# A change to a kernel

A Trainium2 kernel in raw Bass. Each change is traced through the code before it is run; then its result is given, and at the end why.

## The inputs

From the reference program:

~~~python
kernel_name = 'mk_vit_tower_postln_d1_tok_img768_r4_eac02f'
~~~

The reference program's inputs, by name, type and shape:

~~~text
x: float32 [16, 96, 96, 3]
L0_tok_W: float32 [768, 192]
L0_tok_b: float32 [192]
L0_attn_w_qkv: float32 [2304, 192]
L0_attn_w_out: float32 [192, 768]
L0_attn_b_out: float32 [192]
L0_attn_scale: float32 [12]
L0_ffn_Wr: float32 [192, 8]
L0_ffn_br: float32 [8]
L0_ffn_Wgu: float32 [8, 192, 384]
L0_ffn_bgu: float32 [8, 384]
L0_ffn_Wd: float32 [8, 192, 192]
L0_ffn_bd: float32 [8, 192]
~~~

## The kernel

This version passes the check below. Parts that the changes do not touch are left out, as marked.

~~~python
import math
import concourse.bass as bass
from concourse import mybir
from contextlib import ExitStack
D = 192
DA, DB = 128, 64
PD, NC = 768, 6
B, SEQ = 16, 36
T = B * SEQ
TH = T // 2
H, DH = 12, 64
NP = H // 2
E, FI = 8, 192
NPAIR = E // 2
NT = 3 * NPAIR
IMG = 3
GRP = IMG * SEQ
SIZES = [GRP] * (B // IMG) + [SEQ * (B % IMG)] * (B % IMG > 0)
OFFS = [GRP * g for g in range(len(SIZES))]
NG = len(SIZES)
NU = 2 * NG
BANK = 512
HB = 3
LN_EPS, NORM_EPS = 1e-5, 1e-8
ALPHA, LIMIT = 1.702, 7.0
GLU_LIMIT = LIMIT / (1.0 + math.exp(-ALPHA * LIMIT))
MASKED = -2.0 ** 126
C_TOKB, C_BOUT, C_SCALE, C_BR, C_BGU, C_IOTA, C_WR, C_BD = 0, 2, 4, 10, 18, 42, 50, 66
C_SMALL = C_BD + D
TD = 96
LAST_LO = 2 * NT - 2
NACT = 6
XW = T + 2 * 128
STG = 6
STGW = 768
def vit_layer(nc, xw_in, w_qkv_a, w_qkv_b, w_out, w_gu_a, w_gu_b, w_down, small, out):
    f32, f32r, bf16, u32 = mybir.dt.float32, mybir.dt.float32r, mybir.dt.bfloat16, mybir.dt.uint32
    ALU = mybir.AluOpType
    ACT = mybir.ActivationFunctionType
    X = mybir.AxisListType.X
    ctx = ExitStack()
    with ctx:
        def sb(name, shape, dt=f32):
            return ctx.enter_context(nc.sbuf_tensor(name, shape, dt))
        def sem(name):
            return ctx.enter_context(nc.semaphore(name))
        def f(ap):
            return ap.bitcast(f32)
# ... lines 49 to 59 left out
        V = reg_x[:, 0:NG * PD].rearrange("p (g n) -> p g n", g=NG)
# ... lines 61 to 72 left out
        PT = reg_p[:, 12 * GRP:24 * GRP].rearrange("p (k n) -> p k n", k=2)
# ... lines 74 to 120 left out
        ps = ctx.enter_context(nc.psum_tensor("ps", [128, 8, BANK], f32))
        def halves(bank):
            return ps[:, bank:bank + 2, 0:TH]
        def two(ap):
            return ap.rearrange("p (a n) -> p a n", a=2)
# ... lines 126 to 147 left out
        P_GU = [(6, 7), (8, 9), (11, 12), (14, 15)]
        P_WD = [10, 13, 16]
# ... lines 150 to 154 left out
        def raw_piece(k):
            return stage[:, k % STG, :]
        def arrival(k):
            return s_piece[k], 16 * len(pieces[k])
        def gu_place(s):
            return (s + 3) % NPAIR
        def piece_dst(k):
            if k < 6:
                return wqkv[:, k // 2, k % 2]
            s = [i for i in range(NPAIR) if k in P_GU[i]][0]
            return wgu[:, gu_place(s), P_GU[s].index(k)]
        def lo_done(k):
            return (s_wlod, k + 1) if k < 2 else (s_wlop, w_count(k))
        def w_count(k):
            return k - 1 + sum(1 for i in P_WD if i <= k)
        uses = [("qk", m) for m in range(10)] + [("sum", 0), ("qk", 10), ("qk", 11), ("v", 0), ("v", 1), ("sum", 1)]
        uses += [("v", g) for g in range(2, NG)]
        slot = {use: 2 * (n % 4) for n, use in enumerate(uses)}
        def slot_read(use):
            n = uses.index(use)
            if n < 4:
                return None
            kind, j = uses[n - 4]
            return {"qk": s_raw, "sum": s_root, "v": s_vev}[kind], j + 1
        def s_bank(u):
            return 2 * (u % 2)
        O_BANK, W_COL = 6, HB * GRP
        L_BANK, HT_COL, LG_COL = 7, 0, W_COL + GRP
        ACC = 4
        B_BANK = O_BANK
        def ht_bank(g):
            return O_BANK if g < 4 else L_BANK
        def wt_bank(g):
            return O_BANK if g < 3 else L_BANK
        def place(n):
            return n if n < Z0_AT else n + 1
        Z0_AT = NT + 4
        def e_bank(n):
            return 2 * (place(n) % 2)
        def z_bank(a):
            return 2 * ((Z0_AT if a == 0 else 2 * NT + 1) % 2)
        block = ctx.enter_context(nc.Block())
        @block.sync
# ... lines 198 to 214 left out
        def _(pool):
# ... lines 216 to 220 left out
            def fill(ap, base, pattern, value, n):
                pool.wait_ge(s_sel, n)
                nc.gpsimd.affine_select(out=ap, in_=ap, compare_op=ALU.not_equal, fill=value, base=base,
                                        pattern=pattern, channel_multiplier=1).then_inc(s_sel, 1)
# ... lines 225 to 234 left out
            def w_lo(k):
# ... lines 236 to 245 left out
                else:
                    dst = piece_dst(k)
                    if k >= 8:
                        pool.wait_ge(s_v, NG)
                    nc.gpsimd.tensor_tensor(dst[:, 1, :], raw, f(dst[:, 0, :]), ALU.subtract).then_inc(s_wlop, 1)
            def add_square(m):
                pool.wait_ge(s_sq, m + 1)
                if m > 7:
                    pool.wait_ge(s_ssk, m - 7)
                nc.gpsimd.tensor_tensor(ss[:, 1], ss[:, 1], sq[:, m % 3], ALU.add).then_inc(s_ssk, 1)
# ... lines 256 to 259 left out
            def k_norm(g):
                n, o = SIZES[g], OFFS[g]
                kk = qk[:, NP:2 * NP, o:o + n]
                if g == 1:
                    pool.wait_ge(s_r, 2)
                    pool.wait_ge(s_raw, 12)
                nc.gpsimd.tensor_tensor(kk, kk, rnorm[:, 1:2, o:o + n].to_broadcast([128, NP, n]),
                                        ALU.mult).then_inc(s_kn, 1)
            def probs(u):
                n = SIZES[u // 2]
                pool.wait_ge(s_rinv, u + 1)
                pp = Pr[0:n, u % 2, 0:6 * n].rearrange("p (h j) -> p h j", h=6)
                nc.gpsimd.tensor_tensor(pp, pp, rinv[0:n, u % 2, :].unsqueeze(2).to_broadcast([n, 6, n]),
                                        ALU.mult).then_inc(s_p, 1)
            def root(g, n, ve, done):
                pool.wait_ge(ve, g + 1)
                nc.gpsimd.tensor_tensor(rstd[0:n, :], var_e[0:n, :], half[0:n, :], ALU.pow).then_inc(done, 1)
            def gap_exp(g):
                n = SIZES[g]
                pool.wait_ge(s_gap, g + 1)
                nc.gpsimd.tensor_tensor(rt[0:n, 3:4], euler[0:n, :], rt[0:n, 2:3], ALU.pow).then_inc(s_egap, 1)
            def z_root(a):
                pool.wait_ge(s_zve, a + 1)
                nc.gpsimd.tensor_tensor(zrstd[0:TD, a, :], zvar[0:TD, a, :], half[0:TD, :].to_broadcast([TD, 3]),
                                        ALU.pow).then_inc(s_zrstd, 1)
            def act_lo(n):
                pool.wait_ge(s_ahi, n + 1)
                nc.gpsimd.tensor_tensor(acts[:, n % NACT, 1], act_f[:, n % 4], f(acts[:, n % NACT, 0]),
                                        ALU.subtract).then_inc(s_alo, 1)
            w_lo(6)
            w_lo(7)
            k_norm(1)
            for k in range(0, NU):
                if k >= 4 and k % 2 == 0:
                    root(k // 2 - 2, SIZES[k // 2 - 2], s_ve, s_rstd)
                probs(k)
                if k in (0, 2, 4, 6):
                    k_norm(2 + k // 2)
                if k >= 6 and k % 2 == 0:
                    gap_exp(k // 2 - 3)
                if k in (1, 3, 5):
                    w_lo(8 + k // 2)
                if k >= 7:
                    w_lo(k + 4)
            w_lo(16)
            root(4, SIZES[4], s_ve, s_rstd)
            gap_exp(3)
            act_lo(0)
            act_lo(1)
            root(5, SIZES[5], s_ve, s_rstd)
            act_lo(2)
            act_lo(3)
            gap_exp(4)
            act_lo(4)
            act_lo(5)
            gap_exp(5)
# ... lines 316 to 321 left out
        def _(act):
            def x_hi(c):
                act.wait_ge(s_x[c], 16)
                nc.scalar.activation(xw[:, c, 0, :], xs[:, c, :], ACT.Copy).then_inc(s_xhi, 1)
            def w_hi(k):
                act.wait_ge(*arrival(k))
                raw = raw_piece(k)
                if k in P_WD:
                    c = 4 * P_WD.index(k)
                    dst = wd[:, c:c + 4, 0:D]
                    raw = raw.rearrange("p (c n) -> p c n", c=4)
                else:
                    dst = piece_dst(k)[:, 0, :]
                    if k >= 8:
                        act.wait_ge(s_v, NG)
                nc.scalar.activation(dst, raw, ACT.Copy).then_inc(s_whi, 1)
            act.wait_ge(s_small, 16)
# ... lines 339 to 347 left out
            def h_bias(t):
                act.wait_ge(s_htlo, t + 1)
                act.wait_ge(s_smprep, 4)
                nc.scalar.activation(two(hb[:, t]), halves(4 + 2 * t), ACT.Identity,
                                     bias=tbo[:, t:t + 1]).then_inc(s_hb, 1)
            h_bias(0)
            h_bias(1)
            def square(m):
                act.wait_ge(s_qk, m + 1)
                if 4 <= m % NP:
                    act.wait_ge(s_ssk if m >= NP else s_ssq, m % NP - 3)
                elif m > NP:
                    act.wait_ge(s_ssq, 5)
                dst = ss[:, m // NP] if m % NP == 0 else sq[:, m % 3]
                nc.scalar.activation(two(dst), halves(slot["qk", m]), ACT.Square).then_inc(s_sq, 1)
            def root(t):
                act.wait_ge(s_fold, t + 1)
                nc.scalar.activation(two(rnorm[:, t]), halves(slot["sum", t]), ACT.Sqrt).then_inc(s_root, 1)
            def first_root(t):
                act.wait_ge(s_rec0, t + 1)
                nc.scalar.activation(rnorm[:, t, 0:GRP], rnorm[:, t, 0:GRP], ACT.Sqrt).then_inc(s_r0, 1)
            def norm_ln(t):
                act.wait_ge(s_root, t + 1)
                nc.scalar.activation(rnorm[:, t, GRP:T], rnorm[:, t, GRP:T], ACT.Ln, bias=small_eps[:, :])\
                    .then_inc(s_nln, 1)
            def norm_exp(t):
                act.wait_ge(s_nln, t + 1)
                nc.scalar.activation(rnorm[:, t, GRP:T], rnorm[:, t, GRP:T], ACT.Exp, scale=-0.5).then_inc(s_r, 1)
            def v_evac(g):
                n = SIZES[g]
                act.wait_ge(s_v, g + 1)
                act.wait_ge(s_vev, g)
                nc.scalar.activation(V[0:n, g].rearrange("p (a n) -> p a n", a=2),
                                     ps[0:n, slot["v", g]:slot["v", g] + 2, 0:PD // 2], ACT.Copy).then_inc(s_vev, 1)
# ... lines 382 to 398 left out
            def exps(u):
                n = SIZES[u // 2]
                act.wait_ge(s_sub, u + 1)
                if u >= 2:
                    act.wait_ge(s_pt, u - 1)
                b = s_bank(u)
                nc.scalar.activation(Pr[0:n, u % 2, 0:6 * n].rearrange("p (b n) -> p b n", b=2),
                                     ps[0:n, b:b + 2, 0:HB * n], ACT.Exp).then_inc(s_e, 1)
            def pt_evac(u):
                n = SIZES[u // 2]
                act.wait_ge(s_pt, u + 1)
                if u >= 2:
                    act.wait_ge(s_pv, u - 1)
                nc.scalar.activation(PT[0:n, u % 2, 0:6 * n].rearrange("p (b n) -> p b n", b=2),
                                     ps[0:n, 4:6, 0:HB * n], ACT.Copy).then_inc(s_ptev, 1)
            def o_evac(u):
                g, j = divmod(u, 2)
                n = SIZES[g]
                act.wait_ge(s_pv, u + 1)
                if g >= 2:
                    act.wait_ge(s_op, g - 1)
                nc.scalar.activation(oT[:, g % 2, 3 * j:3 * j + 3, 0:n],
                                     ps[:, O_BANK, 0:HB * n].rearrange("p (m n) -> p m n", m=3), ACT.Copy)\
                    .then_inc(s_oev, 1)
            def h1_evac(g):
                n, o = SIZES[g], OFFS[g]
                act.wait_ge(s_ht, g + 1)
                nc.scalar.activation(h1T[:, 0:2, o:o + n],
                                     ps[:, ht_bank(g), HT_COL:HT_COL + 2 * n].rearrange("p (k n) -> p k n", k=2),
                                     ACT.Copy).then_inc(s_h1hi, 1)
            def choose(g):
                n = SIZES[g]
                iota = sm[0:n, C_IOTA:C_IOTA + 8]
                act.wait_ge(s_idx, g + 1)
                if g >= 1:
                    act.wait_ge(s_w2, 2 * g)
                for j in range(2):
                    nc.scalar.activation(far[0:n, j, :], iota, ACT.Abs, bias=rt[0:n, j:j + 1], scale=-1.0)\
                        .then_inc(s_far, 1)
                act.wait_ge(s_p1, g + 1)
                nc.scalar.activation(p2[0:n, :], rt[0:n, 4:6], ACT.Copy, scale=rt[0:n, 3:4]).then_inc(s_p2, 1)
                act.wait_ge(s_far, 2 * g + 2)
                act.wait_ge(s_p2, g + 1)
                if g >= 1:
                    act.wait_ge(s_wt, g)
                for j, prob in enumerate((rt[0:n, 4:6], p2[0:n, :])):
                    nc.scalar.activation(w2[0:n, 0:64].rearrange("p (a e) -> p a e", a=2)[:, :, 8 * j:8 * j + 8],
                                         far[0:n, j:j + 1, :].to_broadcast([n, 2, 8]), ACT.Relu,
                                         bias=prob[:, 0:1], scale=prob[:, 1:2]).then_inc(s_w2, 1)
            def w2_hi(g):
                n, o = SIZES[g], OFFS[g]
                act.wait_ge(s_wt, g + 1)
                act.wait_ge(s_lgm, min(g + 2, NG))
                nc.scalar.activation(w2T[:, o:o + n], ps[:, wt_bank(g), W_COL:W_COL + n], ACT.Copy).then_inc(s_w2hi, 1)
            def expert(n):
                c = n % NT
                cg = C_BGU + 6 * (c // 3) + c % 3
                act.wait_ge(s_gm, n + 1)
                if n >= 4:
                    act.wait_ge(s_act, n - 3)
                nc.scalar.activation(glu[:, n % 4], ps[:, e_bank(n), 0:TH], ACT.Gelu_apprx_sigmoid,
                                     bias=sm[:, cg:cg + 1]).then_inc(s_glu, 1)
            def act_hi(n):
                act.wait_ge(s_act, n + 1)
                if n >= NACT:
                    act.wait_ge(s_dn, n - NACT + 1)
                nc.scalar.activation(acts[:, n % NACT, 0], act_f[:, n % 4], ACT.Copy).then_inc(s_ahi, 1)
            def z_scale(i):
                act.wait_ge(s_zrstd, 1)
                act.wait_ge(s_znb, 1)
                nc.scalar.activation(res[0:TD, i, :], zs[0:TD, i, :], ACT.Identity, bias=znb[0:TD, i:i + 1],
                                     scale=zrstd[0:TD, 0, i:i + 1]).then_inc(s_res, 1)
            def z_copy(a):
                act.wait_ge(s_dn, NT * (a + 1))
                if a == 1:
                    act.wait_ge(s_zt, 1)
                nc.scalar.activation(zT[:, 0], ps[:, ACC, 0:TH], ACT.Copy).then_inc(s_z, 1)
            def z_evac():
                act.wait_ge(s_zt, 1)
                nc.scalar.activation(zs[0:TD, 0:2, :], ps[0:TD, z_bank(0), 0:2 * D].rearrange("p (i n) -> p i n", i=2),
                                     ACT.Copy).then_inc(s_zs, 1)
                nc.scalar.activation(zs[0:TD, 2, :], ps[0:TD, z_bank(0) + 1, 0:D], ACT.Copy).then_inc(s_zs, 1)
            for k in range(0, NU):
                exps(k)
                if k >= 2:
                    o_evac(k - 2)
                if k >= 1:
                    pt_evac(k - 1)
                if k >= 5 and k % 2 == 1:
                    h1_evac(k // 2 - 2)
                if k >= 7 and k % 2 == 1:
                    choose(k // 2 - 3)
                if k >= 8 and k % 2 == 0:
                    w2_hi(k // 2 - 4)
                if k in (0, 2, 4):
                    w_hi(8 + k // 2)
                if k >= 6:
                    w_hi(k + 5)
            o_evac(10)
            pt_evac(11)
            w2_hi(2)
            expert(0)
            o_evac(11)
            expert(1)
            choose(3)
            h1_evac(4)
            act_hi(0)
            act_hi(1)
            expert(2)
            act_hi(2)
            expert(3)
            act_hi(3)
            w2_hi(3)
            expert(4)
            act_hi(4)
            h1_evac(5)
            choose(4)
            expert(5)
            act_hi(5)
            w2_hi(4)
            expert(6)
            act_hi(6)
            choose(5)
            for n in range(7, 2 * NT):
                expert(n)
                act_hi(n)
                if n == 7:
                    w2_hi(5)
                if n == NT + 3:
                    z_copy(0)
                if n == NT + 4:
                    z_evac()
                if n == 2 * NT - 2:
                    for i in range(3):
# ... lines 533 to 535 left out
        def _(dve):
            def x_lo(c):
                dve.wait_ge(s_x[c], 16)
                dve.wait_ge(s_xhi, c)
                nc.vector.tensor_tensor(xw[:, c, 1, :], xs[:, c, :], f(xw[:, c, 0, :]), ALU.subtract).then_inc(s_xlo, 1)
            def w_lo(k):
                dve.wait_ge(*arrival(k))
                dve.wait_ge(s_whi, k + 1)
                dst = piece_dst(k)
                nc.vector.tensor_tensor(dst[:, 1, :], raw_piece(k), f(dst[:, 0, :]), ALU.subtract).then_inc(s_wlod, 1)
# ... lines 546 to 573 left out
            def raw(m):
                dve.wait_ge(s_sq, m + 1)
                if m < NP:
                    nc.vector.tensor_scalar(two(qk[:, m]), halves(slot["qk", m]), inv_scale[:, m:m + 1], None,
                                            ALU.mult).then_inc(s_raw, 1)
                else:
                    nc.vector.tensor_copy(two(qk[:, m]), halves(slot["qk", m])).then_inc(s_raw, 1)
            def add_square(m):
                if m > 1:
                    dve.wait_ge(s_ssq, m - 1)
                nc.vector.tensor_tensor(ss[:, 0], ss[:, 0], sq[:, m % 3], ALU.add).then_inc(s_ssq, 1)
            def first_norm(t):
                dve.wait_ge(s_root, t + 1)
                nc.vector.tensor_scalar_add(rnorm[:, t, 0:GRP], rnorm[:, t, 0:GRP], NORM_EPS).then_inc(s_eps0, 1)
                dve.wait_ge(s_eps0, t + 1)
                nc.vector.reciprocal(rnorm[:, t, 0:GRP], rnorm[:, t, 0:GRP]).then_inc(s_rec0, 1)
# ... lines 590 to 599 left out
            def v_evac(g):
                n = SIZES[g]
                dve.wait_ge(s_v, g + 1)
                if g == NG - 1:
                    dve.wait_ge(s_vev, g)
                nc.vector.tensor_copy(V[0:n, g].rearrange("p (a n) -> p a n", a=2),
                                      ps[0:n, slot["v", g]:slot["v", g] + 2, 0:PD // 2]).then_inc(s_vev, 1)
            def first_k():
                kk = qk[:, NP:2 * NP, 0:GRP]
                dve.wait_ge(s_r0, 2)
                dve.wait_ge(s_raw, 12)
                nc.vector.tensor_tensor(kk, kk, rnorm[:, 1:2, 0:GRP].to_broadcast([128, NP, GRP]),
                                        ALU.mult).then_inc(s_kn0, 1)
# ... lines 613 to 627 left out
            def row_max(u):
                n = SIZES[u // 2]
                dve.wait_ge(s_s, u + 1)
                if u >= 2:
                    dve.wait_ge(s_sub, u - 1)
                b = s_bank(u)
                nc.vector.reduce_max(mx_r[0:n, u % 2, :].rearrange("p (b h) -> p b h", b=2),
                                     ps[0:n, b:b + 2, 0:HB * n].rearrange("p b (h j) -> p b h j", h=HB),
                                     X).then_inc(s_mx, 1)
# ... lines 637 to 645 left out
            def statistics(g, src, st_done, mv_done, ve_done):
                n = src.shape[0]
                nc.vector.bn_stats(stats[0:n, :], src).then_inc(st_done, 1)
                dve.wait_ge(st_done, g + 1)
                nc.vector.bn_aggr(mv[0:n, :], stats[0:n, :]).then_inc(mv_done, 1)
                dve.wait_ge(mv_done, g + 1)
                nc.vector.tensor_scalar_add(var_e[0:n, :], mv[0:n, 1:2], LN_EPS).then_inc(ve_done, 1)
            def ln1_stats(g):
                n = SIZES[g]
                dve.wait_ge(s_op, g + 1)
                if g >= 1:
                    dve.wait_ge(s_h1, g)
                statistics(g, ps[0:n, L_BANK, 0:D], s_st, s_mv, s_ve)
            def ln1(g):
                n = SIZES[g]
                dve.wait_ge(s_rstd, g + 1)
                if g >= 2:
                    dve.wait_ge(s_ht, g - 1)
                nc.vector.tensor_scalar(h1[0:n, g % 2, 0:D], ps[0:n, L_BANK, 0:D], mv[0:n, 0:1], rstd[0:n, 0:1],
                                        ALU.subtract, ALU.mult).then_inc(s_h1, 1)
            def h1_lo(g):
                n, o = SIZES[g], OFFS[g]
                dve.wait_ge(s_h1hi, g + 1)
                nc.vector.tensor_tensor(h1T[:, 2, o:o + n], ps[:, ht_bank(g), HT_COL:HT_COL + n], f(h1T[:, 0, o:o + n]),
                                        ALU.subtract).then_inc(s_h1lo, 1)
                nc.vector.tensor_tensor(h1T[up, 1, o:o + n], ps[up, ht_bank(g), HT_COL + n:HT_COL + 2 * n],
                                        f(h1T[up, 1, o:o + n]), ALU.subtract).then_inc(s_h1lo, 1)
            def router_top(g):
                n = SIZES[g]
                dve.wait_ge(s_lgm, g + 1)
                if g >= 1:
                    dve.wait_ge(s_w2hi, g)
                    dve.wait_ge(s_w2, 2 * g)
                nc.vector.tensor_tensor(lg[0:n, :], ps[0:n, ht_bank(g), LG_COL:LG_COL + 8], sm[0:n, C_BR:C_BR + 8],
                                        ALU.add).then_inc(s_lg, 1)
                if g >= 1:
                    w2_lo(g - 1)
                dve.wait_ge(s_lg, g + 1)
                nc.vector.max(top[0:n, :], lg[0:n, :]).then_inc(s_top, 1)
                dve.wait_ge(s_top, g + 1)
                nc.vector.tensor_scalar(rt[0:n, 2:3], top[0:n, 1:2], top[0:n, 0:1], None, ALU.subtract)\
                    .then_inc(s_gap, 1)
                nc.vector.max_index(top_i[0:n, :], top[0:n, :], lg[0:n, :]).then_inc(s_ti, 1)
                dve.wait_ge(s_ti, g + 1)
                nc.vector.tensor_copy(rt[0:n, 0:2], top_i[0:n, 0:2]).then_inc(s_idx, 1)
            def router_weights(g):
                n = SIZES[g]
                dve.wait_ge(s_egap, g + 1)
                nc.vector.tensor_scalar(rt[0:n, 6:7], rt[0:n, 3:4], 1.0, None, ALU.add).then_inc(s_rs, 1)
                nc.vector.tensor_scalar(rt[0:n, 7:8], rt[0:n, 3:4], -1.0, -1.0, ALU.mult, ALU.add).then_inc(s_rs, 1)
                dve.wait_ge(s_rs, 2 * g + 2)
                nc.vector.reciprocal(rt[0:n, 4:6], rt[0:n, 6:8]).then_inc(s_p1, 1)
            def w2_lo(g):
                n, o = SIZES[g], OFFS[g]
                dve.wait_ge(s_w2hi, g + 1)
                nc.vector.tensor_tensor(w2T[32:48, o:o + n], ps[32:48, wt_bank(g), W_COL:W_COL + n],
                                        f(w2T[32:48, o:o + n]), ALU.subtract).then_inc(s_w2lo, 1)
            def up_in(n):
                c = n % NT
                dve.wait_ge(s_um, n + 1)
                if n >= 4:
                    dve.wait_ge(s_act, n - 3)
                nc.vector.tensor_scalar(upw[:, n % 4], ps[:, e_bank(n) + 1, 0:TH], bup1[:, c:c + 1], LIMIT + 1,
                                        ALU.add, ALU.min).then_inc(s_u, 1)
            def weigh(n):
                dve.wait_ge(s_bm, n + 1)
                dve.wait_ge(s_u, n + 1)
                nc.vector.scalar_tensor_tensor(out=upw[:, n % 4], in0=upw[:, n % 4], scalar=1.0 - LIMIT,
                                               in1=ps[:, B_BANK, 0:TH], op0=ALU.max, op1=ALU.mult).then_inc(s_b, 1)
            def expert_in(n):
                up_in(n)
                weigh(n)
                expert_act(n)
            def expert_act(n):
                dve.wait_ge(s_glu, n + 1)
                dve.wait_ge(s_b, n + 1)
                if n >= 4:
                    dve.wait_ge(s_alo, min(n - 3, LAST_LO))
                nc.vector.scalar_tensor_tensor(out=act_f[:, n % 4], in0=glu[:, n % 4], scalar=GLU_LIMIT,
                                               in1=upw[:, n % 4], op0=ALU.min, op1=ALU.mult).then_inc(s_act, 1)
            def act_lo(n):
                dve.wait_ge(s_ahi, n + 1)
                nc.vector.tensor_tensor(acts[:, n % NACT, 1], act_f[:, n % 4], f(acts[:, n % NACT, 0]),
                                        ALU.subtract).then_inc(s_alod, 1)
            def z_tail(a):
                dve.wait_ge(s_dn, NT * (a + 1))
                if a == 1:
                    dve.wait_ge(s_zt, 1)
                nc.vector.tensor_copy(zT[:, 1], ps[:, ACC + 1, 0:TH]).then_inc(s_zd, 1)
            def z_tile(a, i):
                if a == 0:
                    return zs[0:TD, i, :]
                return ps[0:TD, z_bank(1) + i // 2, D * (i % 2):D * (i % 2) + D]
            def ln2_stats(a, i):
                if a == 0:
                    dve.wait_ge(s_zs, 2)
                else:
                    dve.wait_ge(s_zt, 2)
                nc.vector.bn_stats(zstats[0:TD, i, :], z_tile(a, i)).then_inc(s_zst, 1)
                dve.wait_ge(s_zst, 3 * a + i + 1)
                nc.vector.bn_aggr(zmv[0:TD, a, i, :], zstats[0:TD, i, :]).then_inc(s_zmv, 1)
            def ln2_var(a):
                dve.wait_ge(s_zmv, 3 * a + 3)
                nc.vector.tensor_scalar_add(zvar[0:TD, a, :], zmv[0:TD, a, :, 1], LN_EPS).then_inc(s_zve, 1)
            def ln2_scale(a):
                dve.wait_ge(s_zrstd, a + 1)
                dve.wait_ge(s_res, 3)
                for i in range(3):
                    nc.vector.tensor_scalar(res[0:TD, 3 * a + i, :], z_tile(a, i), zmv[0:TD, a, i, 0:1],
                                            zrstd[0:TD, a, i:i + 1], ALU.subtract, ALU.mult).then_inc(s_res, 1)
            row_max(0)
            q_norm(1)
            for k in range(0, NU):
                if k >= 4 and k % 2 == 0:
                    ln1_stats(k // 2 - 2)
                if k + 1 < NU:
                    row_max(k + 1)
                if k >= 4 and k % 2 == 0:
                    ln1(k // 2 - 2)
                if k in (1, 3, 5, 7):
                    q_norm(k // 2 + 2)
                sum_recip(k)
                if k == 0:
                    v_evac(5)
                if k >= 6 and k % 2 == 0:
                    router_top(k // 2 - 3)
                if k >= 7 and k % 2 == 1:
                    router_weights(k // 2 - 3)
                if k >= 5 and k % 2 == 1:
                    h1_lo(k // 2 - 2)
            ln1_stats(4)
            router_top(3)
            ln1(4)
            up_in(0)
            router_weights(3)
            up_in(1)
            weigh(0)
            expert_act(0)
            h1_lo(4)
            weigh(1)
            expert_act(1)
            ln1_stats(5)
            expert_in(2)
            ln1(5)
            expert_in(3)
            router_top(4)
            expert_in(4)
            router_weights(4)
            h1_lo(5)
            expert_in(5)
            router_top(5)
            expert_in(6)
            router_weights(5)
            for n in range(7, 2 * NT):
                expert_in(n)
                if n == 7:
                    w2_lo(5)
                if n == NT + 3:
                    z_tail(0)
                if NT + 6 <= n < NT + 9:
                    ln2_stats(0, n - NT - 6)
                if n == NT + 9:
                    ln2_var(0)
# ... lines 809 to 820 left out
        def _(pe):
            mm = nc.tensor.matmul
            def keep_warm(n):
                for _ in range(n):
                    mm(ps[:, 3, :], filler[:, 0:128], filler[:, :], start=True, stop=True)
# ... lines 826 to 885 left out
            def norm_sum(t):
                pe.wait_ge(s_sel, 9)
                pe.wait_ge(s_ssk if t else s_ssq, 5)
                pe.wait_ge(*slot_read(("sum", t)))
                for a in range(2):
                    last = mm(ps[:, slot["sum", t] + a, 0:TH], fold[:, :], ss[:, t, TH * a:TH * a + TH],
                              start=True, stop=True)
                last.then_inc(s_fold, 1)
            def v_proj(g):
                n, o = SIZES[g], OFFS[g]
                if g == 0:
                    pe.wait_ge(*lo_done(5))
                pe.wait_ge(*slot_read(("v", g)))
                tok = slice(o, o + n)
                for a in range(2):
                    cols = slice(PD // 2 * a, PD // 2 * (a + 1))
                    out_ap = ps[0:n, slot["v", g] + a, 0:PD // 2]
                    mm(out_ap, hT[:, 0, tok], wqkv[:, 2, 0, 0, cols], start=True, stop=False)
                    mm(out_ap, hT[:, 0, tok], wqkv[:, 2, 0, 1, cols], start=False, stop=False)
                    mm(out_ap, hT[:, 2, tok], wqkv[:, 2, 0, 0, cols], start=False, stop=False)
                    mm(out_ap, hT[:, 1, tok], wqkv[:, 2, 1, 0, cols], start=False, stop=False)
                    last = mm(out_ap, hT[:, 1, tok], wqkv[:, 2, 1, 1, cols], start=False, stop=True)
                last.then_inc(s_v, 1)
# ... lines 909 to 920 left out
            def scores(u):
                g, j = divmod(u, 2)
                n, o = SIZES[g], OFFS[g]
                b = s_bank(u)
                if u == 0:
                    pe.wait_ge(s_const, 1)
                if u < 2:
                    pe.wait_ge(s_vev, u + 3)
                else:
                    pe.wait_ge(s_e, u - 1)
                for i in range(2):
                    mm(ps[0:n, b + i, 0:HB * n], mask_l[:, 0:n],
                       mask_r[:, :].rearrange("p (h j) -> p h j", h=HB)[:, :, 0:n], start=True, stop=False,
                       skip_group_check=True)
                pe.wait_ge(s_qn, g + 1)
                if g == 0:
                    pe.wait_ge(s_kn0, 1)
                else:
                    pe.wait_ge(s_kn, g)
                for m in range(3):
                    for i in range(2):
                        r = slice(64 * i, 64 * i + 64)
                        last = mm(ps[0:n, b + i, m * n:(m + 1) * n], qk[r, 3 * j + m, o:o + n],
                                  qk[r, NP + 3 * j + m, o:o + n], start=False, stop=False, skip_group_check=True)
                last.then_inc(s_s, 1)
# ... lines 946 to 954 left out
            def p_transpose(u):
                n = SIZES[u // 2]
                if u == 0:
                    pe.wait_ge(s_vev, NG - 1)
                else:
                    pe.wait_ge(s_ptev, u)
                pe.wait_ge(s_p, u + 1)
                for i in range(2):
                    for m in range(3):
                        last = nc.tensor.transpose(ps[0:n, 4 + i, m * n:(m + 1) * n],
                                                   Pr[0:n, u % 2, (3 * i + m) * n:(3 * i + m + 1) * n], ident[0:n, 0:n])
                last.then_inc(s_pt, 1)
            def weighted(u):
                g, j = divmod(u, 2)
                n = SIZES[g]
                pe.wait_ge(s_ptev, u + 1)
                if u == 0:
                    pe.wait_ge(s_vev, NG)
                else:
                    pe.wait_ge(s_oev, u)
                if u >= 4 and u % 2 == 0:
                    pe.wait_ge(s_h1lo, u - 2)
                if u >= 7 and u % 2 == 1:
                    pe.wait_ge(s_w2lo, (u - 5) // 2)
                if u >= 5 and u % 2 == 1:
                    pe.wait_ge(s_lg, (u - 3) // 2)
                for m in range(3):
                    for i in range(2):
                        c = 128 * (3 * j + m) + 64 * i
                        last = mm(ps[64 * i:64 * i + 64, O_BANK, m * n:(m + 1) * n], V[0:n, g, c:c + 64],
                                  PT[0:n, u % 2, (3 * i + m) * n:(3 * i + m + 1) * n], start=True, stop=True)
                last.then_inc(s_pv, 1)
            def project(g):
                n, o = SIZES[g], OFFS[g]
                pe.wait_ge(s_oev, 2 * g + 2)
                if g == 0:
                    pe.wait_ge(s_wo, 16)
                    pe.wait_ge(s_hb, 2)
                else:
                    pe.wait_ge(s_h1, g)
                if g == 5:
                    pe.wait_ge(s_h1lo, 10)
                tok = slice(o, o + n)
                for m in range(NP):
                    mm(ps[0:n, L_BANK, 0:D], oT[:, g % 2, m, 0:n], wout[:, m, :], start=(m == 0), stop=False,
                       skip_group_check=True)
                mm(ps[0:n, L_BANK, 0:DA], hb[:, 0, tok], ident[:, :], start=False, stop=False, skip_group_check=True)
                mm(ps[0:n, L_BANK, DA:D], hb[:, 1, tok], ident[:, 0:DB], start=False, stop=True,
                   skip_group_check=True).then_inc(s_op, 1)
            def h1_transpose(g):
                n = SIZES[g]
                pe.wait_ge(s_oev, min(2 * g + 4, NU))
                if g >= 1:
                    pe.wait_ge(s_lg, g)
                if g >= 2:
                    pe.wait_ge(s_w2lo, g - 1)
                pe.wait_ge(s_h1, g + 1)
                nc.tensor.transpose(ps[:, ht_bank(g), HT_COL:HT_COL + n], h1[0:n, g % 2, 0:DA], ident[0:n, 0:n])
                for i in range(2):
                    last = mm(ps[64 * i:64 * i + 64, ht_bank(g), HT_COL + n:HT_COL + 2 * n], h1[0:n, g % 2, DA:D],
                              ident[0:n, 0:n], start=True, stop=True, skip_group_check=True)
                last.then_inc(s_ht, 1)
            def logits(g):
                n, o = SIZES[g], OFFS[g]
                tok = slice(o, o + n)
                pe.wait_ge(s_h1lo, 2 * (g + 1))
                pe.wait_ge(s_oev, min(2 * g + 5, NU))
                if g >= 4:
                    pe.wait_ge(s_h1, NG)
                out_ap = ps[0:n, ht_bank(g), LG_COL:LG_COL + 8]
                a_hi, a_lo, b_hi, b_lo = small_hi[:, 0:8], small_lo[:, 0:8], small_hi[:, 8:16], small_lo[:, 8:16]
                mm(out_ap, h1T[:, 0, tok], a_hi, start=True, stop=False, skip_group_check=True)
                mm(out_ap, h1T[:, 0, tok], a_lo, start=False, stop=False, skip_group_check=True)
                mm(out_ap, h1T[:, 2, tok], a_hi, start=False, stop=False, skip_group_check=True)
                mm(out_ap, h1T[:, 1, tok], b_hi, start=False, stop=False, skip_group_check=True)
                mm(out_ap, h1T[:, 1, tok], b_lo, start=False, stop=True, skip_group_check=True).then_inc(s_lgm, 1)
            def w_transpose(g):
                n = SIZES[g]
                pe.wait_ge(s_w2, 2 * g + 2)
                pe.wait_ge(s_oev, min(2 * g + 7, NU))
                pe.wait_ge(s_h1lo, 2 * min(g + 2, NG))
                if g >= 1:
                    pe.wait_ge(s_w2lo, g)
                pe.wait_ge(s_lg, g + 1)
                if g >= 3:
                    pe.wait_ge(s_h1, NG)
                nc.tensor.transpose(ps[:, wt_bank(g), W_COL:W_COL + n], w2[0:n, :], ident[0:n, 0:n]).then_inc(s_wt, 1)
            def gate_up(n):
                a, c = divmod(n, NT)
                s, k = divmod(c, 3)
                b = e_bank(n)
                if n == 0:
                    pe.wait_ge(s_e, NU)
                    pe.wait_ge(s_h1lo, 6)
                if n == NT:
                    pe.wait_ge(s_h1lo, 2 * NG)
                if a == 0 and k == 0:
                    pe.wait_ge(*lo_done(P_GU[s][1]))
                back = [q for q in range(2 * NT) if place(q) == place(n) - 2]
                if place(n) - 2 == Z0_AT:
                    pe.wait_ge(s_zs, 2)
                for u in range(2):
                    if back:
                        pe.wait_ge((s_glu, s_u)[u], back[0] + 1)
                    part = slice(384 * u + 128 * k, 384 * u + 128 * k + 128)
                    last = wide(b + u, lambda j: wgu[:, gu_place(s), 0, j, part],
                                lambda j: wgu[:, gu_place(s), 1, j, part], h1T, a)
                    last.then_inc((s_gm, s_um)[u], 1)
            def spread(n):
                a, c = divmod(n, NT)
                s, k = divmod(c, 3)
                if n == 0:
                    pe.wait_ge(s_oev, NU)
                    pe.wait_ge(s_lg, 4)
                    pe.wait_ge(s_w2lo, 3)
                else:
                    pe.wait_ge(s_b, n)
                if n == NT:
                    pe.wait_ge(s_w2lo, NG)
                first = 256 * s + (0, 128, 64)[k]
                mm(ps[:, B_BANK, 0:TH], onehot[:, first:first + 128], w2T[:, TH * a:TH * a + TH], start=True, stop=True)\
                    .then_inc(s_bm, 1)
            def expert(n):
                gate_up(n)
                spread(n)
            def residual(a):
                if a == 0:
                    pe.wait_ge(s_ptev, NU)
                    pe.wait_ge(s_w2lo, 3)
                else:
                    pe.wait_ge(s_w2lo, NG)
                    pe.wait_ge(s_z, 1)
                    pe.wait_ge(s_zd, 1)
                cols = slice(TH * a, TH * a + TH)
                mm(ps[:, ACC, 0:TH], ident_r[:, :], h1T[:, 0, cols], start=True, stop=False, skip_group_check=True)
                mm(ps[:, ACC, 0:TH], ident_r[:, :], h1T[:, 2, cols], start=False, stop=False, skip_group_check=True)
                mm(ps[:, ACC + 1, 0:TH], ident_r[:, :], h1T[:, 1, cols], start=True, stop=False, skip_group_check=True)
                for part in (bd_hi, bd_lo):
                    mm(ps[:, ACC, 0:TH], part[:, 0:DA], w2T[:, cols], start=False, stop=False, skip_group_check=True)
                    mm(ps[0:64, ACC + 1, 0:TH], part[:, DA:D], w2T[:, cols], start=False, stop=False,
                       skip_group_check=True)
            def down(n):
                a, c = divmod(n, NT)
                if a == 0 and c % 4 == 0:
                    pe.wait_ge(*lo_done(P_WD[c // 4]))
                pe.wait_ge(*((s_alo, n + 1) if n < LAST_LO else (s_alod, n + 1 - LAST_LO)))
                hi, lo = acts[:, n % NACT, 0], acts[:, n % NACT, 1]
                end = c == NT - 1
                mm(ps[:, ACC, 0:TH], wd[:, c, 0:DA], hi, start=False, stop=False, skip_group_check=True)
                mm(ps[:, ACC, 0:TH], wd[:, c, 256:384], hi, start=False, stop=False, skip_group_check=True)
                mm(ps[:, ACC, 0:TH], wd[:, c, 0:DA], lo, start=False, stop=end, skip_group_check=True)
                mm(ps[:, ACC + 1, 0:TH], wd[:, c, 128:256], hi, start=False, stop=False, skip_group_check=True)
                mm(ps[0:64, ACC + 1, 0:TH], wd[:, c, 128:192], lo, start=False, stop=end, skip_group_check=True)\
                    .then_inc(s_dn, 1)
# ... lines 1109 to 1126 left out
            for k in range(0, NU):
                subtract_max(k)
                if k + 1 < NU:
                    scores(k + 1)
                if k == 0:
                    v_proj(5)
                if k >= 2:
                    weighted(k - 2)
                if k >= 1:
                    p_transpose(k - 1)
                if k >= 8 and k % 2 == 0:
                    w_transpose(k // 2 - 4)
                if k >= 6 and k % 2 == 0:
                    logits(k // 2 - 3)
                if k >= 5 and k % 2 == 1:
                    h1_transpose(k // 2 - 2)
                if k >= 3 and k % 2 == 1:
                    project(k // 2 - 1)
            weighted(10)
            p_transpose(11)
            w_transpose(2)
            logits(3)
            gate_up(0)
            weighted(11)
            gate_up(1)
            spread(0)
            h1_transpose(4)
            spread(1)
            project(5)
            expert(2)
            residual(0)
            expert(3)
            down(0)
            w_transpose(3)
            logits(4)
            expert(4)
            down(1)
            h1_transpose(5)
            expert(5)
            down(2)
            w_transpose(4)
            logits(5)
            expert(6)
            down(3)
            expert(7)
            down(4)
            w_transpose(5)
            for n in range(8, 2 * NT):
                expert(n)
                if n == NT + 4:
                    residual(1)
                    z_tiles(0)
                if n < NT + 3:
                    down(n - 3)
                elif n > NT + 3:
                    down(n - 4)
            for n in range(2 * NT - 4, 2 * NT):
                down(n)
            z_tiles(1)
def kernel(x, L0_tok_W, L0_tok_b, L0_attn_w_qkv, L0_attn_w_out, L0_attn_b_out, L0_attn_scale, L0_ffn_Wr, L0_ffn_br,
# ... lines 1187 to 1190 left out
    def arr(a):
        return np.asarray(a)
# ... lines 1193 to 1198 left out
    def tiles(a):
        lead = a.shape[0]
        a = a.reshape(lead, NPAIR, 2, 2, FI)
        full = a[..., :DA].transpose(0, 1, 3, 2, 4).reshape(lead, NPAIR, 2, 2 * DA)
        rest = a[..., DA:].transpose(0, 1, 3, 2, 4).reshape(lead, NPAIR, 2, 2 * DB)
        return np.concatenate([full, rest], axis=3).reshape(lead, NPAIR, 6 * 128)
# ... lines 1205 to 1225 left out
    for name, a in ins.items():
        arrays[name] = np.ascontiguousarray(a)
        aps.append(nc.dram_tensor(name, a.shape, mybir.dt.float32, kind="ExternalInput").ap())
    out = nc.dram_tensor("out", (T, D), mybir.dt.float32, kind="ExternalOutput").ap()
# ... lines 1230 to 1233 left out
~~~

## The check

Each version is built for the chip and then run in the instruction-level simulator with its race detector on. The run must end, and the outputs must be finite and agree with the reference within bounds. A version can fail by a data race, a semaphore race, a deadlock, NaN or inf, wrong values, a read of memory that it has not written, or a refusal by the build. The simulator fills memory that was never written with NaN and refuses most reads of bytes that still belong to an earlier tile.

## Change 1, to the kernel above

~~~diff
--- before.py
+++ after.py
@@ -185,7 +185,7 @@
         def ht_bank(g):
             return O_BANK if g < 4 else L_BANK
         def wt_bank(g):
-            return O_BANK if g < 3 else L_BANK
+            return O_BANK if g == 2 else L_BANK
         def place(n):
             return n if n < Z0_AT else n + 1
         Z0_AT = NT + 4
@@ -305,8 +305,8 @@
             root(4, SIZES[4], s_ve, s_rstd)
             gap_exp(3)
             act_lo(0)
+            root(5, SIZES[5], s_ve, s_rstd)
             act_lo(1)
-            root(5, SIZES[5], s_ve, s_rstd)
             act_lo(2)
             act_lo(3)
             gap_exp(4)
@@ -448,7 +448,6 @@
             def w2_hi(g):
                 n, o = SIZES[g], OFFS[g]
                 act.wait_ge(s_wt, g + 1)
-                act.wait_ge(s_lgm, min(g + 2, NG))
                 nc.scalar.activation(w2T[:, o:o + n], ps[:, wt_bank(g), W_COL:W_COL + n], ACT.Copy).then_inc(s_w2hi, 1)
             def expert(n):
                 c = n % NT
@@ -480,6 +479,8 @@
                 nc.scalar.activation(zs[0:TD, 2, :], ps[0:TD, z_bank(0) + 1, 0:D], ACT.Copy).then_inc(s_zs, 1)
             for k in range(0, NU):
                 exps(k)
+                if k in (9, 11):
+                    w2_hi(k // 2 - 4)
                 if k >= 2:
                     o_evac(k - 2)
                 if k >= 1:
@@ -488,42 +489,43 @@
                     h1_evac(k // 2 - 2)
                 if k >= 7 and k % 2 == 1:
                     choose(k // 2 - 3)
-                if k >= 8 and k % 2 == 0:
-                    w2_hi(k // 2 - 4)
                 if k in (0, 2, 4):
                     w_hi(8 + k // 2)
                 if k >= 6:
                     w_hi(k + 5)
             o_evac(10)
             pt_evac(11)
-            w2_hi(2)
             expert(0)
             o_evac(11)
             expert(1)
+            w2_hi(2)
+            h1_evac(4)
             choose(3)
-            h1_evac(4)
+            expert(2)
             act_hi(0)
             act_hi(1)
-            expert(2)
+            expert(3)
             act_hi(2)
-            expert(3)
+            h1_evac(5)
+            expert(4)
             act_hi(3)
+            expert(5)
+            act_hi(4)
+            expert(6)
+            act_hi(5)
             w2_hi(3)
-            expert(4)
-            act_hi(4)
-            h1_evac(5)
             choose(4)
-            expert(5)
-            act_hi(5)
+            expert(7)
+            act_hi(6)
             w2_hi(4)
-            expert(6)
-            act_hi(6)
             choose(5)
-            for n in range(7, 2 * NT):
+            expert(8)
+            act_hi(7)
+            w2_hi(5)
+            act_hi(8)
+            for n in range(9, 2 * NT):
                 expert(n)
                 act_hi(n)
-                if n == 7:
-                    w2_hi(5)
                 if n == NT + 3:
                     z_copy(0)
                 if n == NT + 4:
@@ -673,16 +675,13 @@
             def router_top(g):
                 n = SIZES[g]
                 dve.wait_ge(s_lgm, g + 1)
-                if g >= 1:
-                    dve.wait_ge(s_w2hi, g)
-                    dve.wait_ge(s_w2, 2 * g)
                 nc.vector.tensor_tensor(lg[0:n, :], ps[0:n, ht_bank(g), LG_COL:LG_COL + 8], sm[0:n, C_BR:C_BR + 8],
                                         ALU.add).then_inc(s_lg, 1)
-                if g >= 1:
-                    w2_lo(g - 1)
                 dve.wait_ge(s_lg, g + 1)
                 nc.vector.max(top[0:n, :], lg[0:n, :]).then_inc(s_top, 1)
                 dve.wait_ge(s_top, g + 1)
+                if g >= 1:
+                    dve.wait_ge(s_w2, 2 * g)
                 nc.vector.tensor_scalar(rt[0:n, 2:3], top[0:n, 1:2], top[0:n, 0:1], None, ALU.subtract)\
                     .then_inc(s_gap, 1)
                 nc.vector.max_index(top_i[0:n, :], top[0:n, :], lg[0:n, :]).then_inc(s_ti, 1)
@@ -760,6 +759,8 @@
                     ln1_stats(k // 2 - 2)
                 if k + 1 < NU:
                     row_max(k + 1)
+                if k in (9, 11):
+                    w2_lo(k // 2 - 4)
                 if k >= 4 and k % 2 == 0:
                     ln1(k // 2 - 2)
                 if k in (1, 3, 5, 7):
@@ -779,27 +780,45 @@
             up_in(0)
             router_weights(3)
             up_in(1)
+            w2_lo(2)
+            h1_lo(4)
+            up_in(2)
             weigh(0)
             expert_act(0)
-            h1_lo(4)
+            ln1_stats(5)
             weigh(1)
             expert_act(1)
-            ln1_stats(5)
-            expert_in(2)
             ln1(5)
-            expert_in(3)
+            up_in(3)
+            weigh(2)
+            expert_act(2)
+            h1_lo(5)
+            up_in(4)
+            weigh(3)
+            expert_act(3)
             router_top(4)
-            expert_in(4)
+            up_in(5)
+            weigh(4)
+            expert_act(4)
             router_weights(4)
-            h1_lo(5)
-            expert_in(5)
+            up_in(6)
+            weigh(5)
+            expert_act(5)
+            w2_lo(3)
             router_top(5)
-            expert_in(6)
+            up_in(7)
+            weigh(6)
+            expert_act(6)
             router_weights(5)
-            for n in range(7, 2 * NT):
+            w2_lo(4)
+            up_in(8)
+            weigh(7)
+            expert_act(7)
+            w2_lo(5)
+            weigh(8)
+            expert_act(8)
+            for n in range(9, 2 * NT):
                 expert_in(n)
-                if n == 7:
-                    w2_lo(5)
                 if n == NT + 3:
                     z_tail(0)
                 if NT + 6 <= n < NT + 9:
@@ -974,8 +993,6 @@
                     pe.wait_ge(s_oev, u)
                 if u >= 4 and u % 2 == 0:
                     pe.wait_ge(s_h1lo, u - 2)
-                if u >= 7 and u % 2 == 1:
-                    pe.wait_ge(s_w2lo, (u - 5) // 2)
                 if u >= 5 and u % 2 == 1:
                     pe.wait_ge(s_lg, (u - 3) // 2)
                 for m in range(3):
@@ -992,6 +1009,8 @@
                     pe.wait_ge(s_hb, 2)
                 else:
                     pe.wait_ge(s_h1, g)
+                if g >= 3:
+                    pe.wait_ge(s_w2lo, g - 2)
                 if g == 5:
                     pe.wait_ge(s_h1lo, 10)
                 tok = slice(o, o + n)
@@ -1004,10 +1023,6 @@
             def h1_transpose(g):
                 n = SIZES[g]
                 pe.wait_ge(s_oev, min(2 * g + 4, NU))
-                if g >= 1:
-                    pe.wait_ge(s_lg, g)
-                if g >= 2:
-                    pe.wait_ge(s_w2lo, g - 1)
                 pe.wait_ge(s_h1, g + 1)
                 nc.tensor.transpose(ps[:, ht_bank(g), HT_COL:HT_COL + n], h1[0:n, g % 2, 0:DA], ident[0:n, 0:n])
                 for i in range(2):
@@ -1017,10 +1032,11 @@
             def logits(g):
                 n, o = SIZES[g], OFFS[g]
                 tok = slice(o, o + n)
-                pe.wait_ge(s_h1lo, 2 * (g + 1))
-                pe.wait_ge(s_oev, min(2 * g + 5, NU))
-                if g >= 4:
-                    pe.wait_ge(s_h1, NG)
+                pe.wait_ge(s_h1lo, 2 * (g + 1) if g < 4 else 2 * NG)
+                if g < 4:
+                    pe.wait_ge(s_oev, 2 * g + 5)
+                else:
+                    pe.wait_ge(s_lg, g)
                 out_ap = ps[0:n, ht_bank(g), LG_COL:LG_COL + 8]
                 a_hi, a_lo, b_hi, b_lo = small_hi[:, 0:8], small_lo[:, 0:8], small_hi[:, 8:16], small_lo[:, 8:16]
                 mm(out_ap, h1T[:, 0, tok], a_hi, start=True, stop=False, skip_group_check=True)
@@ -1031,13 +1047,13 @@
             def w_transpose(g):
                 n = SIZES[g]
                 pe.wait_ge(s_w2, 2 * g + 2)
-                pe.wait_ge(s_oev, min(2 * g + 7, NU))
-                pe.wait_ge(s_h1lo, 2 * min(g + 2, NG))
-                if g >= 1:
+                if g < 2:
+                    pe.wait_ge(s_h1, g + 3)
+                elif g == 2:
+                    pe.wait_ge(s_oev, NU)
+                else:
+                    pe.wait_ge(s_lg, NG)
                     pe.wait_ge(s_w2lo, g)
-                pe.wait_ge(s_lg, g + 1)
-                if g >= 3:
-                    pe.wait_ge(s_h1, NG)
                 nc.tensor.transpose(ps[:, wt_bank(g), W_COL:W_COL + n], w2[0:n, :], ident[0:n, 0:n]).then_inc(s_wt, 1)
             def gate_up(n):
                 a, c = divmod(n, NT)
@@ -1130,12 +1146,12 @@
                     scores(k + 1)
                 if k == 0:
                     v_proj(5)
+                if k in (9, 11):
+                    w_transpose(k // 2 - 4)
                 if k >= 2:
                     weighted(k - 2)
                 if k >= 1:
                     p_transpose(k - 1)
-                if k >= 8 and k % 2 == 0:
-                    w_transpose(k // 2 - 4)
                 if k >= 6 and k % 2 == 0:
                     logits(k // 2 - 3)
                 if k >= 5 and k % 2 == 1:
@@ -1144,34 +1160,43 @@
                     project(k // 2 - 1)
             weighted(10)
             p_transpose(11)
-            w_transpose(2)
             logits(3)
             gate_up(0)
             weighted(11)
             gate_up(1)
+            w_transpose(2)
+            h1_transpose(4)
+            gate_up(2)
             spread(0)
-            h1_transpose(4)
+            project(5)
             spread(1)
-            project(5)
-            expert(2)
+            gate_up(3)
+            spread(2)
             residual(0)
-            expert(3)
+            h1_transpose(5)
+            gate_up(4)
+            spread(3)
             down(0)
+            logits(4)
+            gate_up(5)
+            spread(4)
+            down(1)
+            logits(5)
+            gate_up(6)
+            spread(5)
+            down(2)
             w_transpose(3)
-            logits(4)
-            expert(4)
-            down(1)
-            h1_transpose(5)
-            expert(5)
-            down(2)
+            gate_up(7)
+            spread(6)
+            down(3)
             w_transpose(4)
-            logits(5)
-            expert(6)
-            down(3)
-            expert(7)
+            gate_up(8)
+            spread(7)
             down(4)
             w_transpose(5)
-            for n in range(8, 2 * NT):
+            spread(8)
+            down(5)
+            for n in range(9, 2 * NT):
                 expert(n)
                 if n == NT + 4:
                     residual(1)
~~~

### Trace

1. Hunks in order.
 - `wt_bank`: g==2 uses bank 6, all others bank 7, column `W_COL`=324.
 - Pool: `root(5)` moves between `act_lo(0)` and `act_lo(1)` (`s_ve`, `s_rstd`, `s_alo`).
 - ACT `w2_hi`: loses its `s_lgm` wait.
 - ACT loop: `w2_hi(0)` and `w2_hi(1)` move to k=9 and k=11.
 - ACT tail: reordered up to n=8.
 - DVE `router_top`: loses the `s_w2hi` wait and the inner `w2_lo(g-1)`; its `s_w2` wait moves after `s_top`.
 - DVE loop: `w2_lo` at k=9, 11.
 - DVE tail: reordered, with explicit `w2_lo(2..5)`.
 - PE `weighted`: loses `s_w2lo`. `project` gains `s_w2lo >= g-2` for g>=3.
 - PE `h1_transpose`: loses `s_lg` and `s_w2lo`.
 - PE `logits` and `w_transpose`: new wait sets.
 - PE loop: `w_transpose(0)` and `w_transpose(1)` at k=9 and k=11. PE tail: reordered.

2. Constants: T=576, TH=288, SIZES=[108]*5+[36], NG=6, NU=12, NT=12. Bank 7 holds `project` output 0:192, transposes of h1 for g>=4 at 0:216, w2 transposes at 324:432 and logits for g>=4 at 432:440.

3. Does `w_transpose(0)` in bank 7 meet a DVE read of LN1? At PE k=9 it follows `project(2)` (k=7) and precedes `project(3)`. It waits `pe.wait_ge(s_h1, g + 3)`, i.e. 3, so `ln1(2)` has finished reading bank 7. The next writer, `project(3)`, waits `s_w2lo >= 1`, and `w2_lo(0)` waits `s_w2hi >= 1`, so both readers are done. For g=1 the numbers are `s_h1 >= 4` and `project(4)` on `s_w2lo >= 2`. The PSUM page wants different engines kept apart by bank and quadrant; these waits do so. Closed.

4. Can k=9 stall? `w_transpose(0)` needs `s_w2 >= 2`, from `choose(0)` at ACT k=7, fed by `router_top(0)` (DVE k=6) and `router_weights(0)` (k=7). `s_h1 >= 3` comes from `ln1(2)` at DVE k=8. ACT k=9 runs `exps(9)` and then waits `s_wt >= 1`. DVE k=9 runs `row_max(10)`, whose `scores(10)` is issued before `w_transpose(0)`, and then `w2_lo(0)`. No cycle; k=11 has the same form.

5. `h1_transpose` without `s_lg`: does it overlap the DVE read of logits in bank 6? `h1_transpose(1)` follows `weighted(5)`, which waits `s_lg >= 1`; g=2 follows `weighted(7)` at `s_lg >= 2`; g=3 follows `weighted(9)` at 3. `h1_transpose(4)` is in bank 7, where `s_h1 >= 5` puts `ln1(4)` behind it. The lost `s_w2lo` covered w2 columns in bank 6 that are now in bank 7. Closed by `pe.wait_ge(s_lg, (u - 3) // 2)`.

6. `router_top(g)` now writes `lg` and `top` before its `s_w2` wait. Is there a reader left from g-1? The previous `max` was waited through `s_top`, and `max_index` through `s_ti`. The gap subtraction of g-1 reads `top`; `router_weights(g-1)` lies between and waits `s_egap >= g`, which the Pool issues after `s_gap >= g`. `rt` is written only after `s_w2 >= 2g`. Closed.

7. Bank 6 around `w_transpose(2)`: it waits `s_oev >= 12`, after `weighted(11)`, which waited `s_lg >= 4`; `logits(3)` waited `s_h1lo >= 8`. Afterwards `spread(0)` waits `s_w2lo >= 3`. Closed.

8. Tail, first part. PE: `w_transpose(2)`, `h1_transpose(4)`, `gate_up(2)`, `spread(0)`, `project(5)`. ACT: `w2_hi(2)`, `h1_evac(4)`, `choose(3)`. DVE: `w2_lo(2)`, `h1_lo(4)`, `up_in(2)`, `weigh(0)`. `project(5)` needs `s_w2lo` 3 and `s_h1lo` 10, both issued by DVE before `ln1_stats(5)`. Pool `root(5)` needs `s_ve` 6 after `act_lo(0)`, which needs `act_hi(0)`, which needs `expert_act(0)`, ahead of `ln1_stats(5)`. `ln1(5)` then gets `s_rstd` 6. This part advances.

9. Tail, middle. `h1_transpose(5)` needs `s_h1` 6; `h1_evac(5)` and `h1_lo(5)` bring `s_h1lo` to 12. `logits(4)` waits 12 and `s_lg >= 4`. DVE `router_top(4)` takes `s_lgm` 5 and makes `s_lg` 5; its `s_w2 >= 8` comes from `choose(3)`. `logits(5)` waits `s_lg >= 5` and runs. PE goes on to `gate_up(6)`, `spread(5)`, `down(2)`.

10. Then PE reaches `w_transpose(3)`. Its branch reads `pe.wait_ge(s_lg, NG)`, so it needs `s_lg` at 6. Who makes the sixth increment? `s_lg` is incremented once per `router_top`, so it is the first operation of `router_top(5)`. The DVE order is `expert_act(5)`, `w2_lo(3)`, `router_top(5)`.

11. What does `w2_lo(3)` wait for? `dve.wait_ge(s_w2hi, g + 1)` = 4. The fourth `s_w2hi` is ACT `w2_hi(3)`, behind `act.wait_ge(s_wt, g + 1)` = 4. The fourth `s_wt` is `w_transpose(3)` itself. So PE waits `s_lg` 6 from DVE, DVE waits `s_w2hi` 4 from ACT, and ACT waits `s_wt` 4 from PE. At that point the values are `s_lg`=5, `s_w2hi`=3, `s_wt`=3.

12. Can anything else break the circle? Before the change, `router_top(5)` did its `lg` add, waiting only for g=4's `s_w2hi` of 5, and `w_transpose` asked only `s_lg >= g+1`, so 4 for g=3. The new wait asks 6 while `w2_lo(3)` stands in front. Each engine's instruction stream stops at its wait, so `router_top(5)` cannot pass `w2_lo(3)`. The left-out function bodies (`subtract_max`, `sum_recip`, `z_tiles` and others) are not shown, but `s_lg` counts group logits and every printed threshold matches one increment per group. ACT's `expert(6)` and `act_hi(5)` before `w2_hi(3)` are satisfied: `gate_up(6)` precedes `w_transpose(3)`, and `expert_act(5)` needs only `spread(5)`, also ahead.

13. Remaining places, briefly: `w_transpose(4)` and `w_transpose(5)` with `s_w2lo` 4 and 5 are guarded against the earlier reads. PE's `down` order stays consecutive, since `down(5)` precedes the loop whose n=9 issues `down(6)`. Neither adds a fault.

14. Weighing: the bank accesses examined before the tail's middle are ordered by printed waits, so no race was found ahead of the stall. The three-engine circle among `w_transpose(3)`, `w2_hi(3)` and `w2_lo(3)` holds on every schedule. The forecast is that the run stops there with PE, ACT and DVE each waiting.

Verdict before the run: it deadlocks (chance of passing: 3 in 100).

### Result

The version deadlocked.

~~~text
DeadlockException: Deadlock detected!
simulate(): machine quiescent with 21 timeline(s) still parked — deadlock:
  core 0 I-1186: parked on SemWait { wait: SyncWait { sync_type: semaphore, id: 191, ant_name: Some("s_w2hi"), wait_mode: sem_ge_imm, wait_value: Some(4), wait_reg: None }, receive_overhead_ns: 7 }
  core 0 I-2373: parked on SemWait { wait: SyncWait { sync_type: semaphore, id: 179, ant_name: Some("s_lg"), wait_mode: sem_ge_imm, wait_value: Some(6), wait_reg: None }, receive_overhead_ns: 12 }
  core 0 I-287: parked on SemWait { wait: SyncWait { sync_type: semaphore, id: 181, ant_name: Some("s_gap"), wait_mode: sem_ge_imm, wait_value: Some(6), wait_reg: None }, receive_overhead_ns: 35 }
[cut]
~~~

## Trying a fix

Step 11 found this fault: `s_w2hi` at 4 is the wait of DVE's `w2_lo(3)`, and `s_lg` at 6 that of PE's `w_transpose(3)`. Pool's `s_gap` at 6, from `gap_exp(5)`, is a consequence. `router_top(5)` must precede `w2_lo(3)`; the bank 7 guard stays.

~~~diff
--- before.py
+++ after.py
@@ -805,6 +805,6 @@
             weigh(5)
             expert_act(5)
+            router_top(5)
             w2_lo(3)
-            router_top(5)
             up_in(7)
             weigh(6)
~~~

`logits(5)` is already issued, so `router_top(5)` raises `s_lg` to 6 before its own wait for `s_w2` 10. That frees `w_transpose(3)`, `w2_hi(3)` and `choose(4)`, which supplies the 10. `w2_lo(3)` then gives `w_transpose(4)` its `s_w2lo` 4. The later router and expert waits also trace through without a circle. The risk is a race in the tail that the stall hid, or left-out Pool lines; the printed bank guards weigh against one. Chance of passing: 90 in 100.

The patched version passed the check.

The run confirms that the swap cures the cycle: `router_top(5)` now raises `s_lg` before `w2_lo(3)` waits, and the guard in `w_transpose(3)` is untouched. The patched version was not run on a chip. It gives up the change's order of these two calls, so `w2_lo(3)` also follows the ranking in `router_top(5)` and its wait for `s_w2` 10. `w_transpose(4)` already needed that count, so no wait is added there.

## Why change 1 failed

A wait can be met only if nothing ahead of its increment, on that increment's engine, depends on the waiting instruction. The rule comes from the code: each stream stops at its wait.

Before the change `w_transpose(3)` asked for `s_lg` 4, which `router_top(3)` supplies. `w2_lo(3)` stood inside `router_top(4)`, after its `lg` add, so no increment that `w_transpose(3)` needed lay behind it.

A chip would hang too (not run): the Trainium skill's page "Debugging Trainium Hangs" names an unsatisfiable set of semaphore waits as a cause.

The trace in hindsight. The forecast of the trace was right. Steps 10 and 11 decided it, and they hold.
- **Step 5:** "covered w2 columns in bank 6 that are now in bank 7" is false for two groups. `h1_transpose(4)` covered group 2, which stays in bank 6; `h1_transpose(5)` covered group 3, already in bank 7.
- **Step 12:** "waiting only for g=4's `s_w2hi` of 5" is false. The old `router_top(5)` also waited `s_lgm` 6 and `s_w2` 10.
- **Step 12:** "`expert_act(5)` needs only `spread(5)`" is false. It waits `s_glu` 6, `s_b` 6 and `s_alo` 2; all are reachable before the stall.

The printed messages show two of the cycle's three waits, `s_w2hi` 4 on DVE and `s_lg` 6 on PE; ACT's wait for `s_wt` 4 is read from the code. The failing run did not settle the tail work after the stall. The patched version ran through that work and the race detector reported nothing.

To carry over. When a wait's count is raised or instructions are reordered, find the instruction that makes the last increment the wait needs. Check that neither it nor anything ahead of it on its engine waits, directly or through other engines, for the waiting instruction or for anything behind that one on its own engine.
